# A change to a kernel

A Trainium2 kernel in Tile for eight cores. Each change is traced through the code before it is run; then its result is given, and at the end why.

## The inputs

From the reference program:

~~~python
kernel_name = 'mk_hybrid_d1_jaxref_r8_5f1b7d'
~~~

The reference program's inputs, by name, type and shape, before any split over the cores:

~~~text
L0_attn_a_x: bfloat16 [8, 512, 128]
L0_attn_a_w_qkv: bfloat16 [128, 384]
L0_attn_a_b_qkv: bfloat16 [384]
L0_attn_a_w_out: bfloat16 [128, 128]
L0_attn_a_b_out: bfloat16 [128]
L0_attn_a_ln_g: bfloat16 [128]
L0_attn_a_ln_b: bfloat16 [128]
L0_attn_b_Wq: bfloat16 [128, 128]
L0_attn_b_Wk: bfloat16 [128, 128]
L0_attn_b_Wv: bfloat16 [128, 128]
L0_attn_b_Wo: bfloat16 [128, 128]
L0_ffn_Wr: bfloat16 [8, 128]
L0_ffn_br: bfloat16 [8]
L0_ffn_W1: bfloat16 [8, 512, 128]
L0_ffn_b1: bfloat16 [8, 512]
L0_ffn_W2: bfloat16 [8, 128, 512]
L0_ffn_b2: bfloat16 [8, 128]
L0_ffn_ln_w: bfloat16 [128]
L0_ffn_ln_b: bfloat16 [128]
~~~

## The kernel

This version passes the check below.

~~~python
import numpy as np
import ml_dtypes
import concourse.bass as bass
import concourse.tile as tile
from concourse import mybir
F = mybir.dt.float32
B = mybir.dt.bfloat16
R = mybir.dt.float32r
ACT = mybir.ActivationFunctionType
ALU = mybir.AluOpType
AX = mybir.AxisListType
def input_shard_spec():
    return {"L0_attn_a_x": (("core_a", "core_b", "hbm"), None, None)}
def _consts():
    ident = np.eye(128, dtype=np.float32)
    cent = ident - 1.0 / 128.0
    blk = np.full((128, 128), -1e30, np.float32)
    for h in range(16):
        blk[8 * h:8 * h + 8, 8 * h:8 * h + 8] = 0.0
    caus = np.where(np.arange(128)[:, None] > np.arange(128)[None, :], -1e30, 0.0).astype(np.float32)
    fold = ident.copy()
    fold[:, 127] = -1.0
    fold[127, :] = 0.0
    return np.concatenate([ident, cent, fold.T, caus, blk, -ident[:, 0:8]], axis=1).astype(ml_dtypes.bfloat16)
def kernel(tc, ins, outs):
    nc = tc.nc
    V, A, G, T, S = nc.vector, nc.scalar, nc.gpsimd, nc.tensor, nc.sync
    I = {k[3:]: v for k, v in ins.items()}
    cb_d = nc.inline_tensor(_consts(), name="cb_np")
    with tc.sbuf_pool(name="per", bufs=1) as P, tc.sbuf_pool(name="wk", bufs=2) as W, \
            tc.psum_pool(name="big", bufs=2) as PB, tc.psum_pool(name="ac", bufs=1) as PA, tc.psum_pool(name="sm", bufs=1) as PS, \
            tc.psum_pool(name="half", bufs=2) as PY:
        def per(name, shape, dt):
            return P.tile(shape, dt, name=name)
        def view(t, shape):
            n = int(np.prod(shape[1:]))
            v = t[0:shape[0], 0:n]
            if len(shape) == 3:
                v = v.rearrange("p (a b) -> p a b", b=shape[2])
            return v
        def sm(shape, dt=F):
            return view(PS.tile([128, 512 if dt == F else 1024], dt, name="sm", tag="sm"), shape)
        def acc(shape):
            return view(PA.tile([128, 512], F, name="acc", tag="acc"), shape)
        def big(shape):
            return view(PB.tile([128, 1024], F, name="big", tag="big"), shape)
        def half(shape):
            return view(PY.tile([128, 512], F, name="half", tag="half"), shape)
        x = per("x", [128, 4, 128], B)
        cb = per("cb", [128, 648], B)
        wqkv = per("wqkv", [128, 384], B)
        gb = per("gb", [128, 2], B)
        brow = per("brow", [1, 512], B)
        wout = per("wout", [128, 128], B)
        w1n = per("w1n", [128, 32, 128], B)
        w1t = per("w1t", [128, 32, 128], B)
        w2t = per("w2t", [128, 4, 8, 128], B)
        wrn = per("wrn", [8, 128], B)
        brr = per("brr", [128, 8], B)
        b2p = per("b2p", [128, 128], B)
        lnwb = per("lnwb", [128, 2, 128], B)
        bw = per("bw", [128, 4, 128], B)
        row = lambda ap: ap.rearrange("(a d) -> a d", a=1)
        col = lambda ap: ap.rearrange("(p a) -> p a", a=1)
        zb = per("zb", [128, 512], B)
        G.memset(zb[:], 0.0)
        G.memset(brr[:], 0.0)
        G.memset(b2p[:], 0.0)
        S.dma_start(out=cb[:, 0:256], in_=cb_d[:, 0:256])
        A.dma_start(out=gb[:, 0:1], in_=col(I["attn_a_ln_g"]))
        S.dma_start(out=x[:], in_=I["attn_a_x"][0].rearrange("(h p b) d -> p h b d", p=128, b=2))
        A.dma_start(out=wqkv[:], in_=I["attn_a_w_qkv"][:, :])
        S.dma_start(out=gb[:, 1:2], in_=col(I["attn_a_ln_b"]))
        S.dma_start(out=brow[:, 0:384], in_=row(I["attn_a_b_qkv"]))
        S.dma_start(out=cb[:, 256:648], in_=cb_d[:, 256:648])
        S.dma_start_transpose(out=w1n[:].rearrange("p a b -> p (a b)"), in_=I["ffn_W1"].rearrange("e f d -> (e f) d"))
        S.dma_start(out=wout[:], in_=I["attn_a_w_out"][:, :])
        S.dma_start(out=brow[:, 384:512], in_=row(I["attn_a_b_out"]))
        S.dma_start(out=w1t[127:128, :, :], in_=I["ffn_b1"].rearrange("e (c p) -> (e c) p", p=128).unsqueeze(0))
        S.dma_start(out=wrn[:], in_=I["ffn_Wr"][:, :])
        S.dma_start(out=brr[127:128, :], in_=row(I["ffn_br"]))
        S.dma_start_transpose(out=w2t[:].rearrange("p c e h -> p c (e h)"), in_=I["ffn_W2"].rearrange("e h f -> (e h) f"))
        S.dma_start(out=b2p[0:8, :], in_=I["ffn_b2"][:, :])
        S.dma_start(out=lnwb[:, 0, :], in_=row(I["ffn_ln_w"]).broadcast_to([128, 128]))
        S.dma_start(out=lnwb[:, 1, :], in_=row(I["ffn_ln_b"]).broadcast_to([128, 128]))
        for i, n in enumerate(("Wq", "Wk", "Wv", "Wo")):
            S.dma_start(out=bw[:, i, :], in_=I["attn_b_" + n][:, :])
        identb, centb = cb[:, 0:128], cb[:, 128:256]
        unfoldb, causb, blkb = cb[:, 256:384], cb[:, 384:512], cb[:, 512:640]
        ident = per("ident", [128, 128], F)
        ones_row = per("ones_row", [1, 128], B)
        mhalf = per("mhalf", [128, 8], F)
        dum = per("dum", [128, 8], F)
        cwpad = per("cwpad", [128, 4, 128], B)
        vx = per("vx", [128, 4, 16, 9], B)
        wqP = per("wqP", [128, 512], R)
        wkP = per("wkP", [128, 512], R)
        wvt = per("wvt", [128, 128], R)
        wot = per("wot", [128, 128], B)
        wrt = per("wrt", [128, 8], R)
        xhb = [per("xhb%d" % h, [128, 256], B) for h in range(2)]
        xhr = [per("xhr%d" % h, [128, 256], R) for h in range(2)]
        xaT = per("xaT", [128, 512], R)
        kp = per("kp", [128, 4, 512], R)
        qs = per("qs", [128, 4, 512], R)
        x1 = per("x1", [128, 4, 128], F)
        x2 = [per("x2%d" % h, [128, 2, 128], F) for h in range(2)]
        x3 = [per("x3%d" % h, [128, 2, 128], F) for h in range(2)]
        x4 = [per("x4%d" % h, [128, 2, 128], B) for h in range(2)]
        every = [per("every%d" % h, [128, 8, 256], B) for h in range(2)]
        E = mybir.EngineType
        def rsqrt(out, in_):
            G.tensor_tensor(out=out, in0=in_, in1=mhalf[:, 0:in_.shape[1]], op=ALU.pow)
        class Stats:
            def __init__(self, blocks, eps, nm):
                n = len(blocks)
                st = W.tile([128, n, 6], F, name="st_" + nm, tag="st")
                self.ag = ag = W.tile([128, n, 2], F, name="ag_" + nm, tag="ag")
                ve = W.tile([128, n], F, name="ve_" + nm, tag="ve")
                self.rs = W.tile([128, n], F, name="rs_" + nm, tag="rs")
                for i, b in enumerate(blocks):
                    V.bn_stats(out=st[:, i, :], in_=b)
                for i in range(n):
                    V.bn_aggr(out=ag[:, i, :], in_=st[:, i, :])
                V.tensor_scalar(out=ve[:], in0=ag[:, :, 1], scalar1=eps, scalar2=None, op0=ALU.add)
                rsqrt(self.rs[:], ve[:])
        class Norm:
            def __init__(self, nm, xs):
                self.nm, self.xs = nm, xs
            def a(self):
                self.s = Stats([self.xs[:, b, :] for b in range(2)], 1e-5, self.nm)
            def b(self, eng=V):
                self.xh = W.tile([128, 2, 128], F, name="xh_" + self.nm, tag="xh")
                for b in range(2):
                    eng.tensor_scalar(out=self.xh[:, b, :], in0=self.xs[:, b, :], scalar1=self.s.ag[:, b, 0:1], scalar2=self.s.rs[:, b:b + 1],
                                    op0=ALU.subtract, op1=ALU.mult)
            def b_shift(self):
                self.sh = W.tile([128, 2], F, name="sh_" + self.nm, tag="sh")
                V.scalar_tensor_tensor(out=self.sh[:], in0=self.s.ag[:, :, 0], scalar=-1.0, in1=self.s.rs[:], op0=ALU.mult, op1=ALU.mult)
            def b_act(self):
                self.xh = W.tile([128, 2, 128], F, name="xh_" + self.nm, tag="xh")
                for b in range(2):
                    A.activation(self.xh[:, b, :], self.xs[:, b, :], ACT.Identity, scale=self.s.rs[:, b:b + 1], bias=self.sh[:, b:b + 1])
            def c(self):
                self.xp = sm([128, 256])
                for b in range(2):
                    T.transpose(self.xp[:, 128 * b:128 * b + 128], self.xh[:, b, :], ident[:])
        with tc.manual_schedule(engines={E.PE, E.Activation, E.DVE, E.Pool}):
            V.memset(mhalf[:], -0.5)
            V.memset(ones_row[:], 1.0)
            A.activation(dum[:], mhalf[:], ACT.Exp)
            for h in range(2):
                V.tensor_scalar(out=xhr[h][96:128, :], in0=zb[96:128, 0:256], scalar1=1.0, scalar2=None, op0=ALU.add)
                G.memset(xhb[h][96:128, :], 1.0)
            G.memset(cwpad[:], 0.0)
            wu = big([128, 1024])
            for k in range(6):
                T.matmul(wu[:, 512 * (k % 2):512 * (k % 2) + 512], lhsT=zb[:, 0:128], rhs=zb[:], start=True, stop=True)
            st = per("st_x", [128, 4, 6], F)
            ag = per("ag_x", [128, 4, 2], F)
            gf = per("gf", [128, 1], F)
            V.tensor_copy(gf[:], gb[:, 0:1])
            gc = per("gc", [128, 2, 128], B)
            V.tensor_scalar(out=gc[:, 0, :], in0=centb, scalar1=gf[:, 0:1], scalar2=None, op0=ALU.mult)
            V.scalar_tensor_tensor(out=gc[:, 1, :], in0=centb, scalar=gf[:, 0:1], in1=gc[:, 0, :], op0=ALU.mult, op1=ALU.subtract)
            for b in range(4):
                V.bn_stats(out=st[:, b, :], in_=x[:, b, :])
            for b in range(4):
                V.bn_aggr(out=ag[:, b, :], in_=st[:, b, :])
            v2 = per("v2", [128, 8], F)
            V.tensor_scalar(out=v2[:, 0:4], in0=ag[:, :, 1], scalar1=1.0 + 1e-5, scalar2=1e-10, op0=ALU.mult, op1=ALU.add)
            r2 = per("r2", [128, 8], F)
            rsqrt(r2[:, 0:2], v2[:, 0:2])
            rsqrt(r2[:, 2:4], v2[:, 2:4])
            xTp = sm([128, 512], B)
            for b in range(4):
                T.transpose(xTp[:, 128 * b:128 * b + 128], x[:, b, :], identb)
            T.matmul(wu[:, 0:512], lhsT=zb[:, 0:128], rhs=zb[:], start=True, stop=True)
            kvp, cbp = half([128, 256]), half([128, 256])
            for k in range(2):
                T.matmul(kvp, lhsT=gc[:, k, :], rhs=wqkv[:, 128:384], start=k == 0, stop=k == 1)
            xT = per("xT", [128, 512], B)
            A.copy(xT[:], xTp)
            wkv = per("wkv", [128, 2, 256], B)
            A.copy(wkv[:, 0, :], kvp)
            V.tensor_tensor(out=wkv[:, 1, :], in0=kvp, in1=wkv[:, 0, :], op=ALU.subtract)
            V.tensor_scalar(out=v2[:, 4:8], in0=ag[:, :, 1], scalar1=1e-5, scalar2=None, op0=ALU.add)
            rsqrt(r2[:, 4:8], v2[:, 4:8])
            kv = per("kv", [128, 4, 256], F)
            kvb = big([128, 4, 256])
            def kv_mm(k):
                for b in range(4):
                    T.matmul(kvb[:, b, :], lhsT=xT[:, 128 * b:128 * b + 128], rhs=wkv[:, k, :], start=k == 0 and b % 2 == 0, stop=k == 1, skip_group_check=True)
            kv_mm(0)
            kv_mm(1)
            T.matmul(cbp, lhsT=gb[:, 1:2].broadcast_to([128, 128]), rhs=wqkv[:, 128:384], start=True, stop=False)
            T.matmul(cbp, lhsT=ones_row[:], rhs=brow[:, 128:384], start=False, stop=True)
            ckv = per("ckv", [128, 256], F)
            A.copy(ckv[:], cbp)
            aqp = sm([128, 129])
            for k in range(2):
                T.matmul(aqp[:, 0:128], lhsT=wqkv[:, 0:128], rhs=gc[:, k, :], start=k == 0, stop=k == 1)
            T.matmul(aqp[:, 128:129], lhsT=wqkv[:, 0:128], rhs=gb[:, 1:2], start=True, stop=False)
            T.matmul(aqp[:, 128:129], lhsT=brow[:, 0:128], rhs=ones_row[:, 0:1], start=False, stop=True)
            aq = per("aq", [128, 130], F)
            A.copy(aq[:, 0:129], aqp)
            for b in range(4):
                V.scalar_tensor_tensor(out=kv[:, b, :], in0=kvb[:, b, :], scalar=r2[:, b:b + 1], in1=ckv[:], op0=ALU.mult, op1=ALU.add)
            ktv = acc([128, 128])
            for b in range(4):
                T.matmul(ktv, lhsT=kv[:, b, 0:128], rhs=kv[:, b, 128:256], start=b == 0, stop=b == 3)
            woutf = per("woutf", [128, 128], F)
            A.copy(woutf[:], wout[:])
            def w1_prep(q):
                wp = big([128, 8, 128])
                for k in range(2):
                    T.matmul(wp[:, 4 * k:4 * k + 4, :], lhsT=unfoldb, rhs=w1n[:, 8 * q + 4 * k:8 * q + 4 * k + 4, :], start=True, stop=True)
                A.copy(w1t[0:127, 8 * q:8 * q + 8, :], wp[0:127])
            def w1_half(k):
                wp = half([128, 4, 128])
                T.matmul(wp, lhsT=unfoldb, rhs=w1n[:, 4 * k:4 * k + 4, :], start=True, stop=True)
                V.tensor_copy(w1t[0:127, 4 * k:4 * k + 4, :], wp[0:127])
            sk = per("sk", [128, 128], F)
            V.tensor_tensor(out=sk[:], in0=ktv, in1=blkb, op=ALU.add)
            nmx = per("nmx", [128, 3], F)
            V.tensor_reduce(out=nmx[:, 0:1], in_=sk[:], axis=AX.X, op=ALU.max, negate=True)
            A.activation(sk[:], sk[:], ACT.Exp, bias=nmx[:, 0:1], accum_out=nmx[:, 1:2])
            xx = per("xx", [128, 4, 128], F)
            for b in range(2):
                V.tensor_scalar(out=xx[:, b, :], in0=x[:, b, :], scalar1=ag[:, b, 0:1], scalar2=r2[:, 4 + b:5 + b], op0=ALU.subtract, op1=ALU.mult)
            G.tensor_tensor(out=xx[:, 0:2], in0=xx[:, 0:2], in1=x[:, 0:2], op=ALU.add)
            V.reciprocal(nmx[:, 2:3], nmx[:, 1:2])
            V.tensor_scalar(out=sk[:], in0=sk[:], scalar1=nmx[:, 2:3], scalar2=None, op0=ALU.mult)
            w1_prep(0)
            w1_prep(1)
            atp = sm([128, 129])
            T.matmul(atp, lhsT=sk[:], rhs=aq[:, 0:129], start=True, stop=True)
            for b in range(2, 4):
                V.tensor_scalar(out=xx[:, b, :], in0=x[:, b, :], scalar1=ag[:, b, 0:1], scalar2=r2[:, 4 + b:5 + b], op0=ALU.subtract, op1=ALU.mult)
            G.tensor_tensor(out=xx[:, 2:4], in0=xx[:, 2:4], in1=x[:, 2:4], op=ALU.add)
            at = per("at", [128, 129], F)
            V.tensor_copy(at[:], atp)
            mp, cyp = half([128, 128]), half([128, 128])
            T.matmul(mp, lhsT=at[:, 0:128], rhs=woutf[:], start=True, stop=True)
            T.matmul(cyp, lhsT=at[:, 128:129].broadcast_to([128, 128]), rhs=woutf[:], start=True, stop=False)
            T.matmul(cyp, lhsT=ones_row[:], rhs=brow[:, 384:512], start=False, stop=True)
            mh = per("mh", [128, 2, 128], B)
            A.copy(mh[:, 0, :], mp)
            V.tensor_tensor(out=mh[:, 1, :], in0=mp, in1=mh[:, 0, :], op=ALU.subtract)
            hv = lambda t, h: t[:, 2 * h:2 * h + 2, :]
            cyb = cyp.unsqueeze(1).broadcast_to([128, 2, 128])
            V.tensor_tensor(out=xx[:, 0:2], in0=xx[:, 0:2], in1=cyb, op=ALU.add)
            ypp = big([128, 4, 128])
            for k in range(2):
                for b in range(4):
                    T.matmul(ypp[:, b, :], lhsT=xT[:, 128 * b:128 * b + 128], rhs=mh[:, k, :], start=k == 0 and b == 0, stop=k == 1, skip_group_check=True)
            wrp = acc([128, 8])
            T.matmul(wrp, lhsT=wrn[:], rhs=identb[0:8, 0:8], start=True, stop=False)
            T.matmul(wrp, lhsT=wrn[:, 127:128].broadcast_to([8, 128]), rhs=cb[0:8, 640:648], start=False, stop=False)
            T.matmul(wrp, lhsT=identb, rhs=brr[:], start=False, stop=True)
            A.activation(dum[:], mhalf[:], ACT.Gelu)
            w1_prep(2)
            class FFN:
                def __init__(f, nm, hf, xs, pool=False, be=3):
                    f.nm, f.hf, f.xs, f.pool, f.be = nm, hf, xs, pool, be
                    f.n = Norm(nm, xs)
                def evac_b(f, on_act=False):
                    (A.copy if on_act else V.tensor_copy)(xhb[f.hf][0:127, :], f.n.xp[0:127, :])
                def evac_r(f, on_act=False):
                    (A.copy if on_act else V.tensor_copy)(xhr[f.hf][0:127, :], f.n.xp[0:127, :])
                def router_a(f):
                    f.xb = W.tile([128, 2, 128], F, name="xb_" + f.nm, tag="xb")
                    G.tensor_tensor(out=f.xb[:], in0=f.xs, in1=lnwb[:, 1, :].unsqueeze(1).broadcast_to([128, 2, 128]), op=ALU.add)
                    f.lgp = sm([128, 2, 8])
                    for b in range(2):
                        T.matmul(f.lgp[:, b, :], lhsT=xhr[f.hf][:, 128 * b:128 * b + 128], rhs=wrt[:], start=True, stop=True)
                def router_b(f):
                    f.lg = W.tile([128, 2, 8], F, name="lg_" + f.nm, tag="lg")
                    f.mx = W.tile([128, 2, 8], F, name="mx_" + f.nm, tag="mx")
                    f.dd = W.tile([128, 3, 2], F, name="dd_" + f.nm, tag="dd")
                    f.cwa = W.tile([128, 2, 2, 8], F, name="cwa_" + f.nm, tag="cwa")
                    V.tensor_copy(f.lg[:], f.lgp)
                    for b in range(2):
                        V.max(out=f.mx[:, b, :], in_=f.lg[:, b, :])
                    V.tensor_tensor(out=f.dd[:, 0, :], in0=f.mx[:, :, 0], in1=f.mx[:, :, 1], op=ALU.subtract)
                    for k in range(2):
                        V.tensor_tensor(out=f.cwa[:, k], in0=f.lg[:], in1=f.mx[:, :, k:k + 1].broadcast_to([128, 2, 8]), op=ALU.is_ge)
                def router_c(f):
                    A.activation(f.dd[:, 1, :], f.dd[:, 0, :], ACT.Tanh, scale=0.5)
                    V.tensor_scalar(out=f.dd[:, 2, :], in0=f.dd[:, 1, :], scalar1=-0.5, scalar2=0.5, op0=ALU.mult, op1=ALU.add)
                    f.cw = W.tile([128, 2, 8], F, name="cw_" + f.nm, tag="cw")
                    for k in range(2):
                        V.tensor_tensor(out=f.cwa[:, k], in0=f.cwa[:, k], in1=f.dd[:, 1 + k, :].unsqueeze(2).broadcast_to([128, 2, 8]), op=ALU.mult)
                    V.tensor_tensor(out=f.cw[:], in0=f.cwa[:, 0], in1=f.cwa[:, 1], op=ALU.add)
                    V.tensor_copy(cwpad[:, 2 * f.hf:2 * f.hf + 2, 0:8], f.cw[:])
                def router_d(f):
                    ctp = sm([128, 256], B)
                    for b in range(2):
                        T.transpose(ctp[:, 128 * b:128 * b + 128], cwpad[:, 2 * f.hf + b, :], identb)
                    f.ct = W.tile([128, 256], B, name="ct_" + f.nm, tag="ct")
                    V.tensor_copy(f.ct[:], ctp)
                def bias(f):
                    zp = acc([128, 2, 128])
                    for b in range(2):
                        T.matmul(zp[:, b, :], lhsT=f.ct[:, 128 * b:128 * b + 128], rhs=b2p[:], start=True, stop=True)
                    V.tensor_tensor(out=f.z[:], in0=zp, in1=f.n.xh[:] if f.pool else f.z[:], op=ALU.add)
                def up(f, e):
                    h = big([128, 4, 256])
                    for c in range(4):
                        T.matmul(h[:, c, :], lhsT=w1t[:, 4 * e + c, :], rhs=xhb[f.hf][:], start=True, stop=True)
                    g = W.tile([128, 4, 256], B, name="g", tag="g", bufs=3)
                    A.activation(g[:], h, ACT.Gelu)
                    return g
                def down(f, e, g):
                    y = half([128, 2, 128])
                    for b in range(2):
                        for c in range(4):
                            T.matmul(y[:, b, :], lhsT=g[:, c, 128 * b:128 * b + 128], rhs=w2t[:, c, e, :], start=c == 0, stop=c == 3)
                    if f.pool and e < 7:
                        ym = W.tile([128, 2, 128], F, name="ym", tag="ym", bufs=4)
                        V.tensor_tensor(out=ym[:], in0=y, in1=f.cw[:, :, e:e + 1].broadcast_to([128, 2, 128]), op=ALU.mult)
                        G.tensor_tensor(out=f.z[:], in0=f.z[:], in1=ym[:], op=ALU.add)
                    else:
                        src = f.z if f.pool or e else f.n.xh
                        for b in range(2):
                            V.scalar_tensor_tensor(out=f.z[:, b, :], in0=y[:, b, :], scalar=f.cw[:, b, e:e + 1], in1=src[:, b, :], op0=ALU.mult, op1=ALU.add)
                def tail_a(f):
                    f.tail_s()
                    f.tail_z()
                def tail_s(f):
                    f.s = Stats([f.z[:, b, :] for b in range(2)], 1e-12, f.nm + "z")
                def tail_z(f):
                    f.zt = W.tile([128, 2, 128], F, name="zt_" + f.nm, tag="zt")
                    for b in range(2):
                        V.scalar_tensor_tensor(out=f.zt[:, b, :], in0=f.z[:, b, :], scalar=f.s.ag[:, b, 0:1], in1=lnwb[:, 0, :],
                                               op0=ALU.subtract, op1=ALU.mult)
                def tail_b(f, xo):
                    for b in range(2):
                        V.scalar_tensor_tensor(out=xo[:, b, :], in0=f.zt[:, b, :], scalar=f.s.rs[:, b:b + 1], in1=f.xb[:, b, :], op0=ALU.mult, op1=ALU.add)
            def ffn_pair(fs, first, hooks):
                us = [(f, e) for f in fs for e in range(8)]
                gs = {}
                def up(i):
                    if i < 16:
                        f, e = us[i]
                        gs[i] = f.up(e)
                up(0)
                up(1)
                for st in first:
                    st()
                for i, (f, e) in enumerate(us):
                    up(i + 2)
                    for st in hooks.get(i - 0.5, ()):
                        st()
                    if e == 0:
                        f.z = W.tile([128, 2, 128], F, name="z_" + f.nm, tag="z")
                    if f.pool and e == 0:
                        f.bias()
                    f.down(e, gs.pop(i))
                    if not f.pool and e == f.be:
                        f.bias()
                    for st in hooks.get(i, ()):
                        st()
            class Prep(Norm):
                def __init__(self, hf, xs):
                    super().__init__("b%d" % hf, xs)
                    self.hf = hf
                    self.hs = slice(256 * hf, 256 * hf + 256)
                def d(self, on_act=False):
                    (A.copy if on_act else V.tensor_copy)(xaT[:, self.hs].rearrange("d (p b) -> d b p", b=2), self.xp.rearrange("d (b p) -> d b p", b=2))
                def strips(self, is_k, g0, ps=None, gn=2):
                    w, dst = (wkP, kp) if is_k else (wqP, qs)
                    pp = (ps or sm)([128, gn, 256])
                    for k in range(gn):
                        T.matmul(pp[:, k, :], lhsT=w[:, 128 * (g0 + k):128 * (g0 + k) + 128], rhs=xaT[:, self.hs], start=True, stop=True)
                    self.ev = lambda on_act=True: (A.copy if on_act else V.tensor_copy)(dst[:, g0:g0 + gn, self.hs], pp)
                def vals(self):
                    vp = sm([128, 2, 128])
                    for b in range(2):
                        blk = 2 * self.hf + b
                        T.matmul(vp[:, b, :], lhsT=xaT[:, 128 * blk:128 * blk + 128], rhs=wvt[:], start=True, stop=True)
                    for b in range(2):
                        A.copy(vx[:, 2 * self.hf + b, :, 0:8], vp[:, b, :].rearrange("p (h r) -> p h r", r=8))
            nu = [0]
            class Attn:
                def __init__(self, hf):
                    self.hf = hf
                def start(self):
                    self.pvt = acc([128, 288])
                    T.matmul(self.pvt, lhsT=zb[:, 0:128], rhs=zb[:, 0:288], start=True, stop=False, skip_group_check=True)
                def unit(self, blk, i, pre):
                    nj = blk + 1
                    n = 128 * nj
                    gn = (4, 2, 1, 1)[blk]
                    g0, s0 = gn * (i // 2), 2 * (i % 2)
                    b = blk % 2
                    qb = slice(128 * blk, 128 * blk + 128)
                    nu[0] += 1
                    joint = nu[0] % 3 != 0
                    if joint:
                        t = PB.tile([128, 2, 512], F, name="big", tag="big")[:, :, 0:gn * n].rearrange("p s (g k) -> p s g k", g=gn)
                        o = [t[:, 0], t[:, 1]]
                    else:
                        o = [half([128, gn, n]), half([128, gn, n])]
                    for u in range(2):
                        T.matmul(o[u][:, :, 128 * blk:n], lhsT=causb, rhs=identb.unsqueeze(1).broadcast_to([128, gn, 128]), start=True, stop=False, skip_group_check=True)
                    for k in range(gn):
                        for u in range(2):
                            s = s0 + u
                            T.matmul(o[u][:, k, :], lhsT=qs[32 * s:32 * s + 8, g0 + k, qb], rhs=kp[32 * s:32 * s + 8, g0 + k, 0:n],
                                     start=False, stop=k == gn - 1, skip_group_check=True)
                    for p in pre:
                        p()
                    mn = W.tile([128, 2, 4], F, name="mn", tag="mn", bufs=6)
                    if joint:
                        V.tensor_reduce(out=mn[:, :, 0:gn], in_=t, axis=AX.X, op=ALU.max, negate=True)
                    else:
                        for u in range(2):
                            V.tensor_reduce(out=mn[:, u, 0:gn], in_=o[u], axis=AX.X, op=ALU.max, negate=True)
                    def soft():
                        self.soft(blk, i, o, mn)
                    return soft
                def soft(self, blk, i, o, mn):
                    nj = blk + 1
                    n = 128 * nj
                    gn = (4, 2, 1, 1)[blk]
                    g0, s0 = gn * (i // 2), 2 * (i % 2)
                    b = blk % 2
                    pt = W.tile([128, 1024], B, name="pt", tag="pt", bufs=6)
                    ptT = W.tile([128, 8, 128], B, name="ptT", tag="ptT", bufs=8)
                    pv = pt[:, 0:2 * gn * n].rearrange("p (s g k) -> p s g k", s=2, g=gn)
                    for u in range(2):
                        for k in range(gn):
                            A.activation(pv[:, u, k, :], o[u][:, k, :], ACT.Exp, bias=mn[:, u, k:k + 1])
                    S.dma_start_transpose(out=ptT[:, 0:2 * gn * nj, :], in_=pt[:, 0:2 * gn * n])
                    def prod():
                        for u in range(2):
                            for k in range(gn):
                                hh = 4 * (g0 + k) + s0 + u
                                for j in range(nj):
                                    T.matmul(self.pvt[:, 144 * b + 9 * hh:144 * b + 9 * hh + 9], lhsT=ptT[:, (u * gn + k) * nj + j, :], rhs=vx[:, j, hh, :],
                                             start=False, stop=False, skip_group_check=True)
                    prods.append(prod)
                def e1(self):
                    pv3 = self.pvt.rearrange("p (h r) -> p h r", r=9)
                    rc = W.tile([128, 32], F, name="rc", tag="rc")
                    V.reciprocal(rc[:], pv3[:, :, 8])
                    self.ob = W.tile([128, 2, 128], B, name="ob", tag="ob")
                    V.tensor_tensor(out=self.ob[:].rearrange("p a (h r) -> p (a h) r", r=8), in0=pv3[:, :, 0:8], in1=rc[:].unsqueeze(2).broadcast_to([128, 32, 8]), op=ALU.mult)
                def e2(self):
                    self.otp = sm([128, 256], B)
                    for b in range(2):
                        T.transpose(self.otp[:, 128 * b:128 * b + 128], self.ob[:, b, :], identb)
                def e3(self, on_act=False):
                    self.ot = W.tile([128, 256], B, name="ot", tag="ot")
                    (A.copy if on_act else V.tensor_copy)(self.ot[:], self.otp)
                def e4(self):
                    ov = self.ot[:].rearrange("d (p b) -> d b p", b=2)
                    self.yp = sm([128, 2, 128])
                    for b in range(2):
                        T.matmul(self.yp[:, b, :], lhsT=ov[:, b, :], rhs=wot[:], start=True, stop=True)
                def e5(self):
                    V.tensor_tensor(out=x3[self.hf][:], in0=self.yp, in1=x2[self.hf][:], op=ALU.add)
            def fill(n, ps=sm):
                o = ps([128, 512])
                for k in range(n):
                    T.matmul(o, lhsT=identb, rhs=w1n[:, 0:4, :], start=True, stop=True)
            def attn_w_prep():
                bwp = sm([128, 512], B)
                for i in range(4):
                    T.transpose(bwp[:, 128 * i:128 * i + 128], bw[:, i, :], identb)
                for w, c, k in ((wqP, 0, float(8 ** -0.5)), (wkP, 128, 1.0)):
                    V.tensor_scalar(out=w[:].rearrange("p (h t r) -> p h t r", t=4, r=8)[:, :, 0, :],
                                    in0=bwp[:, c:c + 128].rearrange("p (h r) -> p h r", r=8),
                                    scalar1=k, scalar2=None, op0=ALU.mult)
                V.tensor_copy(wvt[:], bwp[:, 256:384])
                V.tensor_copy(wot[:], bwp[:, 384:512])
            def send(h):
                with tc.collective(replica_groups=[list(range(8))], shared_outs=[every[h][:]], sems=1) as cc:
                    (recv,) = cc.sems
                    cc.remote_dma_broadcast_einops(every[h][:], x4[h][:].rearrange("p a b -> p (a b)"), remote_sem=recv, repeat="R p f -> S p R f")
                    cc.wait_inc(recv, 16, acquire=[every[h][:]])
                S.dma_start(out=outs[0].rearrange("r (h p b) d -> h p r (b d)", p=128, b=2)[h], in_=every[h][:])
            f0, f1 = FFN("f0", 0, hv(x1, 0)), FFN("f1", 1, hv(x1, 1), True)
            def x1_out(b):
                V.scalar_tensor_tensor(out=x1[:, b, :], in0=ypp[:, b, :], scalar=r2[:, b:b + 1], in1=xx[:, b, :], op0=ALU.mult, op1=ALU.add)
            x1_out(0)
            x1_out(1)
            f0.n.a()
            V.tensor_copy(wrt[:], wrp)
            V.tensor_tensor(out=xx[:, 2:4], in0=xx[:, 2:4], in1=cyb, op=ALU.add)
            V.tensor_copy(ident[:], identb)
            fill(4, acc)
            f0.n.b()
            f0.n.c()
            x1_out(2)
            x1_out(3)
            f1.n.a()
            f0.evac_b(True)
            f0.evac_r(True)
            def consts():
                for w in (wqP, wkP):
                    G.tensor_scalar(out=w[:], in0=zb[:], scalar1=1.0, scalar2=None, op0=ALU.mult)
                V.memset(vx[:], 1.0)
            p0, p1 = Prep(0, x2[0]), Prep(1, x2[1])
            ffn_pair([f0, f1], [f0.router_a, f0.router_b, f1.n.b, f0.router_c], {
                0: [f1.n.c, f1.evac_b, lambda: f1.evac_r(True), lambda: w1_half(6)],
                1: [f0.router_d, lambda: w1_half(7)],
                2: [f1.router_a, f1.router_b],
                3: [f1.router_c],
                4: [consts],
                5: [f1.router_d],
                6: [attn_w_prep],
                7: [f0.tail_a],
                8: [lambda: f0.tail_b(x2[0])],
                9: [p0.a],
                10: [p0.b],
                12: [p0.c, p0.d],
                13: [lambda: p0.strips(True, 0), lambda: p0.ev(False)],
                14: [lambda: p0.strips(False, 0, acc), lambda: p0.ev(), lambda: p0.strips(True, 2), lambda: p0.ev()],
                15: [lambda: p0.strips(False, 2, acc), lambda: p0.ev()],
            })
            a0, a1 = Attn(0), Attn(1)
            g0, g1 = FFN("g0", 0, x3[0][:], be=5), FFN("g1", 1, x3[1][:])
            prods, softs = [], []
            def U(blk, i, pre=(), misc=(), depth=4):
                softs.append((a0 if blk < 2 else a1).unit(blk, i, pre))
                for m in misc:
                    m()
                if len(softs) > 1:
                    softs.pop(0)()
                if len(prods) > depth:
                    prods.pop(0)()
            def pop(n):
                for _ in range(min(n, len(prods))):
                    prods.pop(0)()
            def flush():
                while prods:
                    prods.pop(0)()
            ev = lambda: p1.ev()
            U(1, 0, [f1.tail_a], [p0.vals])
            U(1, 1, [lambda: f1.tail_b(x2[1]), p1.a])
            U(1, 2, [p1.b])
            U(1, 3, [], [p1.c])
            evs = []
            def T_(is_k, g0, ps):
                p1.strips(is_k, g0, ps)
                evs.append(p1.ev)
            def evac():
                while evs:
                    evs.pop(0)(False)
            U(0, 0, [p1.d], [lambda: T_(True, 0, sm), lambda: T_(False, 0, acc)])
            U(0, 1, [evac], [a0.start, lambda: T_(True, 2, sm)])
            U(2, 0, [evac], [lambda: T_(False, 2, sm)])
            U(2, 1, [evac], [p1.vals])
            U(2, 2)
            U(2, 3)
            U(2, 4)
            U(2, 5, [a0.e1], depth=9)
            U(2, 6, [], [a1.start, a0.e2, lambda: a0.e3(True)])
            U(2, 7, [], [a0.e4])
            U(3, 0, [a0.e5, g0.n.a])
            U(3, 1)
            U(3, 2, [g0.n.b_shift], [g0.n.b_act])
            U(3, 3, [], [g0.n.c, lambda: g0.evac_b(True), lambda: g0.evac_r(True)])
            U(3, 4, [], [g0.router_a])
            U(3, 5, [g0.router_b], [g0.router_c])
            U(3, 6)
            U(3, 7)
            softs.pop(0)()
            pop(2)
            fill(6)
            ffn_pair([g0, g1], [lambda: pop(1)], {
                0: [g0.router_d],
                1: [flush, a1.e1],
                1.5: [a1.e2, a1.e3],
                2: [a1.e4, a1.e5, g1.n.a],
                3.5: [g1.n.b],
                4.5: [g1.n.c, g1.evac_b],
                5: [lambda: g1.evac_r(True)],
                6: [g1.router_a, g1.router_b],
                7: [g1.router_c, g0.tail_s],
                8: [g0.tail_z],
                9: [lambda: g0.tail_b(x4[0][:]), lambda: send(0), g1.router_d],
            })
            g1.tail_a()
            g1.tail_b(x4[1][:])
            send(1)
~~~

## The check

Each version is built for the chip and then run in the instruction-level simulator with its race detector on. The run must end, and the outputs must be finite and agree with the reference within bounds. A version can fail by a data race, a semaphore race, a deadlock, NaN or inf, wrong values, a read of memory that it has not written, or a refusal by the build. The simulator fills memory that was never written with NaN and refuses most reads of bytes that still belong to an earlier tile. Tile gives a tile its slot at its first write; tiles of one tag take their slots in the order in which the code first writes them, while other ready work may be reordered; a deadlock over slots is found when the kernel is built. The race detector takes semaphore waits and drains, with what follows from them, as order. Queue order serves between TensorE's matmuls and transposes, except in the row-tile case below; on another engine it does not order a compute instruction's write after an earlier compute instruction's read, whatever the distance. It also counts as data races, when nothing orders them, two engines on one PSUM bank and 32-partition quadrant, reads included; two matmuls from different row tiles of one tiling mode into one bank and quadrant; and two Pool instructions in which different Q7 cores both read or both write the same 16 partitions, the cores being counted from each operand's start partition. A wait on an engine's compute instruction covers its earlier compute instructions. Most reads of SBUF or PSUM bytes last written under another tensor's name are refused, padding included.

## Change 1, to the kernel above

~~~diff
--- before.py
+++ after.py
@@ -316,7 +316,7 @@
                     for b in range(2):
                         for c in range(4):
                             T.matmul(y[:, b, :], lhsT=g[:, c, 128 * b:128 * b + 128], rhs=w2t[:, c, e, :], start=c == 0, stop=c == 3)
-                    if f.pool and e < 7:
+                    if f.pool and e < 6:
                         ym = W.tile([128, 2, 128], F, name="ym", tag="ym", bufs=4)
                         V.tensor_tensor(out=ym[:], in0=y, in1=f.cw[:, :, e:e + 1].broadcast_to([128, 2, 128]), op=ALU.mult)
                         G.tensor_tensor(out=f.z[:], in0=f.z[:], in1=ym[:], op=ALU.add)
@@ -503,23 +503,6 @@
                     G.tensor_scalar(out=w[:], in0=zb[:], scalar1=1.0, scalar2=None, op0=ALU.mult)
                 V.memset(vx[:], 1.0)
             p0, p1 = Prep(0, x2[0]), Prep(1, x2[1])
-            ffn_pair([f0, f1], [f0.router_a, f0.router_b, f1.n.b, f0.router_c], {
-                0: [f1.n.c, f1.evac_b, lambda: f1.evac_r(True), lambda: w1_half(6)],
-                1: [f0.router_d, lambda: w1_half(7)],
-                2: [f1.router_a, f1.router_b],
-                3: [f1.router_c],
-                4: [consts],
-                5: [f1.router_d],
-                6: [attn_w_prep],
-                7: [f0.tail_a],
-                8: [lambda: f0.tail_b(x2[0])],
-                9: [p0.a],
-                10: [p0.b],
-                12: [p0.c, p0.d],
-                13: [lambda: p0.strips(True, 0), lambda: p0.ev(False)],
-                14: [lambda: p0.strips(False, 0, acc), lambda: p0.ev(), lambda: p0.strips(True, 2), lambda: p0.ev()],
-                15: [lambda: p0.strips(False, 2, acc), lambda: p0.ev()],
-            })
             a0, a1 = Attn(0), Attn(1)
             g0, g1 = FFN("g0", 0, x3[0][:], be=5), FFN("g1", 1, x3[1][:])
             prods, softs = [], []
@@ -531,6 +514,25 @@
                     softs.pop(0)()
                 if len(prods) > depth:
                     prods.pop(0)()
+            ffn_pair([f0, f1], [f0.router_a, f0.router_b, f1.n.b, f0.router_c], {
+                0: [f1.n.c, f1.evac_b, lambda: f1.evac_r(True), lambda: w1_half(6)],
+                1: [f0.router_d, lambda: w1_half(7)],
+                2: [f1.router_a, f1.router_b],
+                3: [f1.router_c],
+                4: [consts],
+                5: [f1.router_d],
+                6: [attn_w_prep],
+                7: [f0.tail_a],
+                8: [lambda: f0.tail_b(x2[0])],
+                8.5: [p0.a],
+                9: [p0.b],
+                10: [p0.c, p0.d],
+                11: [lambda: p0.strips(True, 0), lambda: p0.ev(False)],
+                12: [lambda: p0.strips(False, 0, acc), lambda: p0.ev()],
+                13: [lambda: p0.strips(True, 2), lambda: p0.ev(False), lambda: p0.strips(False, 2, acc), lambda: p0.ev()],
+                14: [p0.vals, lambda: U(1, 0)],
+                15: [lambda: A.activation(dum[:], mhalf[:], ACT.Exp)],
+            })
             def pop(n):
                 for _ in range(min(n, len(prods))):
                     prods.pop(0)()
@@ -538,10 +540,9 @@
                 while prods:
                     prods.pop(0)()
             ev = lambda: p1.ev()
-            U(1, 0, [f1.tail_a], [p0.vals])
-            U(1, 1, [lambda: f1.tail_b(x2[1]), p1.a])
-            U(1, 2, [p1.b])
-            U(1, 3, [], [p1.c])
+            U(1, 1, [f1.tail_a])
+            U(1, 2, [lambda: f1.tail_b(x2[1]), p1.a])
+            U(1, 3, [p1.b])
             evs = []
             def T_(is_k, g0, ps):
                 p1.strips(is_k, g0, ps)
@@ -549,13 +550,15 @@
             def evac():
                 while evs:
                     evs.pop(0)(False)
-            U(0, 0, [p1.d], [lambda: T_(True, 0, sm), lambda: T_(False, 0, acc)])
-            U(0, 1, [evac], [a0.start, lambda: T_(True, 2, sm)])
-            U(2, 0, [evac], [lambda: T_(False, 2, sm)])
-            U(2, 1, [evac], [p1.vals])
-            U(2, 2)
+            U(0, 0, [], [p1.c])
+            U(0, 1, [p1.d], [lambda: T_(True, 0, sm), lambda: T_(False, 0, acc)], depth=5)
+            evac()
+            U(2, 0, [], [a0.start, lambda: T_(True, 2, sm)])
+            U(2, 1, [evac], [lambda: T_(False, 2, sm)])
+            U(2, 2, [evac], [p1.vals])
             U(2, 3)
             U(2, 4)
+            pop(1)
             U(2, 5, [a0.e1], depth=9)
             U(2, 6, [], [a1.start, a0.e2, lambda: a0.e3(True)])
             U(2, 7, [], [a0.e4])
~~~

### Trace

1. The hunks, in order.
 - `e < 7` becomes `e < 6`: for f1, expert 6 leaves the `ym` and Pool path and takes the `scalar_tensor_tensor` path on `f.z`. Touches tag `ym`, `f.z`, `f.cw`.
 - The `ffn_pair([f0, f1], ...)` call moves below `a0`, `g0`, `prods`, `softs`, `U`.
 - Its hooks are compressed: `p0.a` at 8.5, `p0.b` at 9, `p0.c/d` at 10, strips at 11 to 13, `p0.vals` and `U(1, 0)` at 14, a dummy Exp on `dum` at 15. Tags `st/ag/rs/xh`, `sm`, `acc`, `big`.
 - `U(1, 1..3)` take over `f1.tail_a`, `tail_b`, `p1.a`, `p1.b`.
 - `p1.c`, `p1.d`, the strips, `a0.start` and `p1.vals` shift by one unit. `depth=5` is set on `U(0, 1)`, and bare `evac()` and `pop(1)` are added.

2. Expert 6 of f1. Does the Vector read of `f.z` meet the last Pool write? At e=5, `G.tensor_tensor(out=f.z[:], ...)` writes z. At e=6, `src = f.z if f.pool or e else f.n.xh` gives `f.z`, and V reads it as `in1` and writes it back. This is a cross-engine read after write on one tile, which Tile's semaphores cover. At e=7, V reads what V wrote at e=6, again a tracked dependency. The operands are `y` (PSUM), `f.cw[:, b, 6:7]` and z in SBUF, so there is one PSUM tensor input, as the Trainium skill's PSUM page requires of VectorE. The sum keeps the same value, y·cw + z. `ym` now has six writers over four slots, each released by a Pool add. Closed.

3. Names. The hook lambda calls `U`, which uses `softs`, `prods`, `a0` and `nu`; all are bound before the moved call. `pop`, `T_` and `evs` are bound later, and `U(1, 0)` calls none of them. Creating `g0, g1` emits nothing, since `Norm.__init__` only stores. Closed.

4. Does key 8.5 run? `hooks.get(i - 0.5, ())` at i=9 asks for 8.5, which is exact. It runs after `up(11)` and before `down(9)`. `f0.tail_b(x2[0])` ran at hook 8, so `x2[0]` is written on V before `p0.a` reads it. `p0.b` at 9 needs `rs` from Pool's pow, queued after Pool's e=0 add (and before the e=1 add); nothing on that Pool chain waits for `p0.b`. Closed.

5. Two-slot statistics tags. The order of Stats is f0.n, f1.n, f0z, p0, f1z, p1, g0.n. p0 takes the slot of f1.n, whose last reader, `f1.n.b`, ran before the loop. f1z (in `U(1, 1)`) takes the slot of f0z, last read in `f0.tail_b` at 8. p1 (in `U(1, 2)`) takes p0's, last read in `p0.b` at 9. g0.n takes f1z's, last read in `f1.tail_b`, just before `p1.a`. For `xh`: p0 takes f0's slot, last read by `down(0)`; p1 in `U(1, 3)` takes f1's, last read by `f1.bias` at i=8. Every reader precedes the new writer in program order. Closed.

6. `sm` and `acc`, one slot each, during the first pair. After `attn_w_prep` (hook 6), `sm` runs: `p0.c` evacuated by `p0.d` on V; strips K0 evacuated on V; strips K2 evacuated on V at 13; vals evacuated by A. `acc`: `f1.bias` zp (i=8) read by V; strips Q0 at 12 evacuated by A; strips Q2 at 13 evacuated by A. Each evacuation is emitted before the next allocator. `wqP`, `wkP`, `wvt` are filled at hooks 4 and 6. No cycle.

7. `U(1, 0)` inside hook 14: could `big` stall? nu=1, so it is joint, and it takes one `big` slot. h14 and h15 were emitted at i=12 and i=13, each with its Gelu on A. The new tile takes h14's slot, freed by a Gelu queued earlier on A. Gelu 15 needs a third `g` slot, that of g12, freed by `down(12)` at i=12, earlier on PE. A's other work before the wait (`p0.ev`, vals copies) depends on PE instructions ahead of `U(1, 0)`. V's reduce then sits between the e=6 and e=7 updates; `down(15)` on PE waits only on a `half` slot freed by V earlier. No cycle.

8. Does `U(1, 0)` read complete operands? It reads `qs[..., 128:256]` and `kp[..., 0:256]` for groups 0 and 1. `p0` writes columns 0:256 of groups 0,1 at 11 and 12, and 2,3 at 13. `p0.xaT` comes from `p0.d` at 10. All precede 14. Its soft is not run there, because `if len(softs) > 1` is false with one entry.

9. The dummy Exp. `A.activation(dum[:], mhalf[:], ACT.Exp)` writes `dum` again; `mhalf` was set at the start, and nobody reads `dum`. The neighbours on A are the vals copies and soft(1,0). Tile tracks the write after write. The last Gelu of the pair was emitted at i=13. Closed.

10. Products against `a0.start`, counted by hand. soft(1,0) runs in `U(1, 1)`: 1 product. `U(1, 2)`: 2. `U(1, 3)`: 3. `U(0, 0)`: 4, not above 4. `U(0, 1)`: 5, not above `depth=5`, so no product runs before `pvt` exists. `U(2, 0)`: its misc runs `a0.start` first, then soft(0,1) makes 6, and one pops, leaving 5. `U(2, 1)` to `U(2, 4)` each add one and pop one: five popped in all. `pop(1)` pops the sixth, (0,1). All of a0's six products, (1,0..3) and (0,0..1), are therefore emitted before `U(2, 5, [a0.e1])`. Four remain, (2,0..3). `U(2, 5)` leaves 5; `U(2, 6)` starts a1 before it pops (2,0). Without `pop(1)` product (0,1) would have come after `a0.e1`; it closes that.

11. Slots for those products. At most six `ptT` are held when soft(0,1) runs, against `bufs=8`. `pt` is freed by its DMA transpose. `mn` has six slots, with two live at most. Closed.

12. `big` and `half` through the units. nu=3 and nu=6 are `U(1, 2)` and `U(0, 1)` and use `half`. `U(1, 1)` takes h15's slot. `U(1, 3)` takes t(1,0), read by soft(1,0) in `U(1, 1)`. `U(0, 0)` takes t(1,1), read in `U(1, 2)`. `U(0, 1)` takes the halves of (1,2), read in `U(1, 3)`. `U(2, 0)` takes t(1,3), read in `U(0, 0)`. Always an earlier emission.

13. p1's chain. `p1.b` is in `U(1, 3)`, `p1.c` in `U(0, 0)` on `sm` after vals, `p1.d` in pre of `U(0, 1)`. Strips K0 (`sm`) and Q0 (`acc`) follow; bare `evac()` copies both before `U(2, 0)` reads group 0. Then `a0.start` takes `acc` after Q0's copy, and K2 takes `sm` after K0's copy. The evac in `U(2, 1)` empties K2 before Q2 takes `sm`; the evac in `U(2, 2)` empties Q2 before `p1.vals`. Group 2 is first read in `U(2, 4)`, group 1 in `U(2, 2)`: both written. vals precedes the first (2,x) product in `U(2, 6)`. `a0.e2` takes `sm` after vals. Closed.

14. Bank conflicts and row tiles. Each u of a unit keeps its own bank (`[128, 2, 512]` or two `half` tiles), as its code is unedited. The new neighbours on PE write other slots, and a reused slot waits for its reader. No open pair.

15. Weighing. No fault was found. The riskiest new access is `a0.e1` reading `pvt` while a product is outstanding; `pop(1)` closes it, and `depth=5` closes the early pop before `a0.start`. The forecast is that the version passes.

Verdict before the run: it passes the check (chance of passing: 93 in 100).

### Result

The version passed the check.

## Why change 1 passed

A near version deadlocked:

~~~text
concourse.bass_interp.DeadlockException: Deadlock detected!
Tile acc_1088 (needed by I-1089, InstMatmult from kernel.py::390) is waiting for a slot of tag 'acc' (without tag= or offset=, a tile's tag is its name) of pool 'ac' (bufs=1); all of that tag's slots are held by acc_947.
If the tiles on a line above must be live at the same time, raise bufs= for their tag or give some of them another tag.
Core 0, ins I-1091, InstMatmult from kernel.py::453 deadlocked waiting for instruction I-1089, InstMatmult from kernel.py::390 to start in instruction I-1091
[cut]
~~~

From that version to this one:

~~~diff
--- before.py
+++ after.py
@@ -559,4 +559,5 @@
             U(2, 3)
             U(2, 4)
+            pop(1)
             U(2, 5, [a0.e1], depth=9)
             U(2, 6, [], [a1.start, a0.e2, lambda: a0.e3(True)])
~~~

The easiest place to break was the single `acc` slot (pool `ac`, bufs=1), held by `a0.pvt` until a0's last product and `a0.e1` are done. `a1.start`, in the misc list of `U(2, 6)`, needs that slot.

Products queue one per unit from `U(1, 1)`. `depth=5` keeps five waiting at `U(0, 1)`, so none runs before `a0.start`. `U(2, 0)` to `U(2, 4)` then pop five: (1,0) to (1,3) and (0,0). Left are (0,1) and (2,0) to (2,3). `pop(1)` emits (0,1), a0's sixth and last, ahead of `a0.e1`. The queue then holds only a1's products, and `a1.start` runs before the first of them is popped.

The near version lacks only that line. `U(2, 5)` has `depth=9` and pops nothing, so (0,1) is emitted after `a1.start`. The message shows it: `acc_1088`, likely a1's `pvt`, waits for the slot held by `acc_947`, likely a0's. The product that would release it sits later in the manually scheduled TensorE order; I-1091, likely the transpose of `a0.e2`, waits behind I-1089.

The deciding rule, from the setup and the message, is that a slot is not handed on while its earlier tile still has an access to come.

On a chip. No chip run of this version is shown, and a pass in the simulator leaves that open.

The trace in hindsight. The forecast was right. Step 10 decided it: its count of five pops, with `pop(1)` taking the sixth product, (0,1), recounts correctly, as do the four left and `U(2, 6)` starting a1 before popping (2,0). It spoke only of (0,1) coming after `a0.e1`; in the near version (0,1) also comes after `a1.start`, and that order ends in a slot deadlock at build. The pass also settles in the simulator the moved statistics and `xh` slots (step 5), the `big` slots (steps 7 and 12) and p1's chain (step 13). One clause is too narrow, without harm: step 7 says `down(15)` waits only on a `half` slot, but it also reads the `g` tile of Gelu 15, which is queued earlier on A.

To carry over. When units move around a delayed queue of products that accumulate into a one-slot PSUM tile, count appends and pops by hand. Check that the tile's last queued product is emitted before its reader and before the next tile of that tag is started.
